# A change to a kernel

A Trainium2 kernel in raw Bass. Each change is traced through the code before it is run; then its result is given, and at the end why.

## The inputs

The reference program's inputs, by name, type and shape:

~~~text
dense_ctx: float32 [512, 16]
ids: int32 [512, 26]
tbl_0: float32 [12500, 32]
tbl_1: float32 [12500, 32]
tbl_2: float32 [1000, 32]
tbl_3: float32 [125000, 32]
tbl_4: float32 [12500, 32]
tbl_5: float32 [125000, 32]
tbl_6: float32 [1000, 32]
tbl_7: float32 [1000, 32]
tbl_8: float32 [12500, 32]
tbl_9: float32 [1000, 32]
tbl_10: float32 [1250, 32]
tbl_11: float32 [12500, 32]
tbl_12: float32 [125000, 32]
tbl_13: float32 [125000, 32]
tbl_14: float32 [1250, 32]
tbl_15: float32 [125000, 32]
tbl_16: float32 [1000, 32]
tbl_17: float32 [12500, 32]
tbl_18: float32 [1250, 32]
tbl_19: float32 [125000, 32]
tbl_20: float32 [12500, 32]
tbl_21: float32 [1250, 32]
tbl_22: float32 [125000, 32]
tbl_23: float32 [1250, 32]
tbl_24: float32 [1250, 32]
tbl_25: float32 [1250, 32]
W_top1: float32 [272, 512]
b_top1: float32 [512]
W_top2: float32 [512, 256]
b_top2: float32 [256]
W_top3: float32 [256, 1]
L0_rec_W1: float32 [128, 26, 26]
L0_rec_b1: float32 [128]
L0_rec_W2: float32 [128, 128, 26]
L0_rec_b2: float32 [128]
~~~

## The kernel

This version passes the check below.

~~~python
from contextlib import ExitStack
import numpy as np
import concourse.bass as bass
from concourse import mybir
F32 = mybir.dt.float32
I32 = mybir.dt.int32
ALU = mybir.AluOpType
ACT = mybir.ActivationFunctionType
P = 128
EMB = 32
FIELDS = 26
HALF = FIELDS // 2
SHIFTS = HALF // 2 + 1
WRAP = SHIFTS - 1
HPAIR = HALF * SHIFTS
PAIRS = 2 * HPAIR + 1
C1 = PAIRS - P
C, D = (0, 5), (5, 6)
JLOW = 11
def inside(group, first):
    f0, size = group
    rows = []
    for d in range(size):
        rows.append((first, f0, d, size - d))
        first += size - d
    return rows
PC = inside(C, HPAIR)
PD = inside(D, PC[-1][0] + 1)
PONE = PD[-1][0] + 1
PCD = PONE + 1
P11 = PCD + C[1] * D[1]
P12 = P11 + JLOW + 1
assert PONE == P - 1 and P12 + HALF == PAIRS
ONE = FIELDS
JW = FIELDS + 1
J1 = JW - JLOW
H = 128
BATCH = 512
TILES = BATCH // P
QUADS = 4
GROUPS = P // QUADS
GSTEP = 8
STEPS = GROUPS // GSTEP
GBANK = 4
NBANK = GBANK * QUADS
NSTEP = GSTEP * QUADS
GPROD = 4
PRODS = GROUPS // GPROD
COL_A = P + 64
COL_B = COL_A + HALF
PCOLS = COL_B + HALF + WRAP
M1 = 64 + HALF
CROSS = HALF * HALF
GRAM = J1 // 2
GSLOTS = 4
BANDS = [(64, 0, 4, 0), (96, 4, 4, 0), (0, 8, 3, 1), (32, 11, 2, 1)]
K1 = 96 + HALF
PARTS = [(0, 13, COL_A), (13, 23, COL_B), (23, 26, COL_B + 10)]
WARM = 24
D_CTX = 16
N_TOP1 = 512
N_TOP2 = 256
MT1 = N_TOP1 // P
MT2 = N_TOP2 // P
RING = [0, 1, 2, 3, 4, 5, 7]
SETUP = [("fold", j, 2) for j in range(0, FIELDS, 2)]
SETUP += [("ctA", x, min(3, HALF - x)) for x in range(0, HALF, 3)]
SETUP += [("ctB", x, min(3, HALF - x)) for x in range(0, HALF, 3)]
SETUP += [("v0", j, min(4, FIELDS - j)) for j in range(HALF, FIELDS, 4)]
SETUP += [("v1", x, min(4, J1 - 1 - x)) for x in range(0, J1 - 1, 4)]
SETUP += [("v0", j, min(4, HALF - j)) for j in range(0, HALF, 4)]
DONE = {kind: q + 1 for q, (kind, first, n) in enumerate(SETUP)}
FOLD_A = 1 + SETUP.index(("fold", HALF - 1, 2))
def dlrm_tower(nc, io, tables, out):
    with ExitStack() as ctx:
        def sb(name, shape, dt=F32):
            return ctx.enter_context(nc.sbuf_tensor(name, shape, dt))
        def sem(name):
            return ctx.enter_context(nc.semaphore(name))
        w1p = sb("w1p", [P, 2, PAIRS + 2 * CROSS])
        w1t = sb("w1t", [P, 2, 1 + GSLOTS, H])
        w2t = sb("w2t", [P, FIELDS, H])
        wt1 = sb("wt1", [P, 2, N_TOP1])
        wt1c = sb("wt1c", [D_CTX, N_TOP1])
        wt2 = sb("wt2", [P, MT1, N_TOP2])
        vec = sb("vec", [P, 9])
        dctx = sb("dctx", [D_CTX, BATCH])
        ident = sb("ident", [P, P])
        ones = sb("ones", [P, P])
        quad = sb("quad", [P, QUADS])
        b2x32 = sb("b2x32", [P, 1])
        w1s = sb("w1s", [P, PAIRS + 2 * CROSS])
        z1w = sb("z1w", [P, 1 + GSLOTS, H])
        ct = [sb(f"ct{s}", [P, HALF, HALF, HALF]) for s in range(2)]
        folded = sb("folded", [P, FIELDS, PAIRS])
        v0 = sb("v0", [P, FIELDS, H])
        v1 = sb("v1", [P, GRAM, H])
        idx = sb("idx", [P, TILES, FIELDS], I32)
        rows = [sb(f"rows{t}", [P, FIELDS, EMB]) for t in range(TILES)]
        prod = sb("prod", [P, GROUPS, PCOLS])
        diag = sb("diag", [P, GROUPS, JW, QUADS])
        t0 = sb("t0", [P, JW, P])
        t1 = sb("t1", [P, GRAM + GSLOTS, P])
        z = [sb(f"z{i}", [P, P]) for i in range(2)]
        h1 = sb("h1", [P, MT1, P])
        h2 = sb("h2", [P, MT2, P])
        y = sb("y", [1, BATCH])
        bank = [ctx.enter_context(nc.psum_tensor(f"bank{i}", [P, 512], F32)) for i in range(8)]
        Z1, Z2 = bank[0], bank[7]
        L1 = [bank[3], bank[4], bank[5], bank[7]]
        L2, L3 = bank[1], bank[0]
        factor = bank[6][:, 0:GROUPS * HALF].rearrange("p (g f) -> p g f", f=HALF)
        s_idx = [sem(f"s_idx{i}") for i in range(2)]
        s_got = [[sem(f"s_got{t}_{part}") for part in range(3)] for t in range(TILES)]
        s_w1p, s_w1t, s_w2, s_vec, s_wt = (sem(n) for n in ("s_w1p", "s_w1t", "s_w2", "s_vec", "s_wt"))
        s_ident = sem("s_ident")
        s_w1s = sem("s_w1s")
        s_z1w = sem("s_z1w")
        s_pad = sem("s_pad")
        s_dv = sem("s_dv")
        s_cross = sem("s_cross")
        s_su = sem("s_su")
        s_sf = sem("s_sf")
        s_turn = [sem(f"s_turn{i}") for i in range(3)]
        s_dup = sem("s_dup")
        s_fac = sem("s_fac")
        s_pa = sem("s_pa")
        s_pb = sem("s_pb")
        s_mom = sem("s_mom")
        s_e0 = sem("s_e0")
        s_eg = sem("s_eg")
        s_z1 = sem("s_z1")
        s_z2 = sem("s_z2")
        s_z1s = sem("s_z1s")
        s_z2s = sem("s_z2s")
        s_l1 = sem("s_l1")
        s_h1 = sem("s_h1")
        s_l2 = sem("s_l2")
        s_h2 = sem("s_h2")
        s_l3 = sem("s_l3")
        s_y = sem("s_y")
        s_out = sem("s_out")
        block = ctx.enter_context(nc.Block())
        @block.sync
        def _(sp):
            sp.dma_start(idx[:, 0, :], io["ids"][:, 0, :]).then_inc(s_idx[0], 16)
            sp.dma_start(w1p[:], io["w1p"]).then_inc(s_w1p, 16)
            sp.dma_start(idx[:, 1:TILES, :], io["ids"][:, 1:TILES, :]).then_inc(s_idx[1], 16)
            sp.dma_start(w2t[:, 0:HALF, :], io["w2t"][:, 0:HALF, :]).then_inc(s_w2, 16)
            sp.dma_start(wt1[:], io["W_top1"][0:2 * H, :].rearrange("(c p) n -> p c n", p=P)).then_inc(s_wt, 16)
            sp.dma_start(wt1c[:], io["W_top1"][2 * H:2 * H + D_CTX, :]).then_inc(s_wt, 16)
            sp.dma_start(wt2[:], io["W_top2"].rearrange("(c p) n -> p c n", p=P)).then_inc(s_wt, 16)
            sp.wait_ge(s_y, TILES)
            sp.dma_start(out.rearrange("(o b) c -> o (b c)", o=1), y[:]).then_inc(s_out, 16)
            sp.wait_ge(s_out, 16)
        @block.gpsimd
        def _(pool):
            nc.gpsimd.memset(ones[:], 1.0).then_inc(s_ident, 1)
            pool.wait_ge(s_ident, 1)
            nc.gpsimd.affine_select(out=ident[:], in_=ones[:], compare_op=ALU.is_equal, fill=0.0, base=0,
                                    pattern=[[-1, P]], channel_multiplier=1).then_inc(s_ident, 1)
            for t in range(TILES):
                if t < 2:
                    pool.wait_ge(s_idx[t], 16)
                for part, (f0, f1, _) in enumerate(PARTS):
                    for f in range(f0, f1):
                        pool.indirect_dma_start(
                            rows[t][:, f, :], None, tables[f],
                            bass.IndirectOffsetOnAxis(ap=idx[:, t, f:f + 1], axis=0)).then_inc(s_got[t][part], 16)
        @block.tensor
        def _(pe):
            pe.wait_ge(s_ident, 2)
            for _ in range(WARM):
                nc.tensor.matmul(bank[7][:, 0:P], ident[:], ident[:], start=True, stop=True)
            def make(q):
                kind, x0, n = SETUP[q]
                ps = bank[RING[q % len(RING)]]
                if q >= len(RING):
                    pe.wait_ge(s_sf, q - len(RING) + 1)
                if kind == "fold":
                    if x0 == 0:
                        pe.wait_ge(s_w1s, 1)
                        pe.wait_ge(s_w2, 32)
                    for i in range(n):
                        mm = nc.tensor.matmul(ps[:, i * PAIRS:(i + 1) * PAIRS], w2t[:, x0 + i, :], w1s[:, 0:PAIRS],
                                              start=True, stop=True)
                elif kind in ("ctA", "ctB"):
                    lo, c0 = (0, PAIRS) if kind == "ctA" else (HALF, PAIRS + CROSS)
                    for i in range(n):
                        mm = nc.tensor.matmul(ps[:, i * CROSS:(i + 1) * CROSS], w2t[:, lo + x0 + i, :],
                                              w1s[:, c0:c0 + CROSS], start=True, stop=True)
                elif kind == "v0":
                    if x0 in (0, HALF):
                        pe.wait_ge(s_cross, 2 if x0 else 3)
                    for i in range(n):
                        mm = nc.tensor.transpose(ps[:, i * H:(i + 1) * H], folded[:, x0 + i, 0:P], ident[:])
                elif kind == "v1":
                    for i in range(n):
                        mm = nc.tensor.transpose(ps[0:C1, i * H:(i + 1) * H], folded[:, JLOW + x0 + i, P:PAIRS], ident[:])
                mm.then_inc(s_su, 1)
            def moments(t):
                pe.wait_ge(s_pa, t + 1)
                for s in range(STEPS):
                    b0 = 3 * (s % 2)
                    if s == 1 and t:
                        pe.wait_ge(s_h1, t * MT1)
                    if s >= 2:
                        pe.wait_ge(s_e0, t * STEPS + s - 1)
                        pe.wait_ge(s_eg, t * STEPS + s - 1)
                    for g in range(GSTEP):
                        G = s * GSTEP + g
                        if G % GPROD == 0:
                            pe.wait_ge(s_pb, t * PRODS + G // GPROD + 1)
                        m0, a0 = bank[b0 + g // GBANK], (g % GBANK) * P
                        m1, a1 = bank[b0 + 2], g * J1 * QUADS
                        mov = diag[:, G, :, :].rearrange("p j r -> p (j r)")
                        nc.tensor.matmul(m0[:, a0:a0 + JW * QUADS], prod[:, G, 0:P], mov, start=True, stop=True)
                        mm = nc.tensor.matmul(m1[0:M1, a1:a1 + J1 * QUADS], prod[:, G, P:P + M1],
                                              mov[:, JLOW * QUADS:], start=True, stop=True)
                    mm.then_inc(s_mom, 1)
            def z2_low():
                for j in range(HALF):
                    nc.tensor.matmul(Z2[:, 0:P], v0[:, j, :], t0[:, j, :], start=j == 0, stop=False)
            def z2_high():
                for j in range(HALF, FIELDS):
                    nc.tensor.matmul(Z2[:, 0:P], v0[:, j, :], t0[:, j, :], start=False, stop=False)
                for x in range(GRAM):
                    k = slice(0, C1 if x == GRAM - 1 else 64 + C1)
                    mm = nc.tensor.matmul(Z2[:, 0:P], v1[k, x, :], t1[k, x, :], start=False, stop=x == GRAM - 1)
                mm.then_inc(s_z2, 1)
            def z1():
                nc.tensor.matmul(Z1[:, 0:P], z1w[:, 0, :], t0[:, ONE, :], start=True, stop=False)
                for x in range(GSLOTS):
                    mm = nc.tensor.matmul(Z1[:, 0:P], z1w[0:K1, 1 + x, :], t1[0:K1, GRAM + x, :], start=False,
                                          stop=x == GSLOTS - 1)
                mm.then_inc(s_z1, 1)
            def chunk(m):
                return slice(m * P, (m + 1) * P)
            def layer1(t):
                for m in range(MT1):
                    if m == MT1 - 1:
                        pe.wait_ge(s_z2s, t + 1)
                    nc.tensor.matmul(L1[m][:, 0:P], wt1c[:, chunk(m)], dctx[:, t * P:(t + 1) * P], start=True, stop=False)
                for m in range(MT1):
                    nc.tensor.matmul(L1[m][:, 0:P], wt1[:, 1, chunk(m)], z[1][:], start=False, stop=False)
                pe.wait_ge(s_z1s, t + 1)
                for m in range(MT1):
                    mm = nc.tensor.matmul(L1[m][:, 0:P], wt1[:, 0, chunk(m)], z[0][:], start=False, stop=True)
                    mm.then_inc(s_l1, 1)
            def layer2(t):
                if t < TILES - 1:
                    pe.wait_ge(s_e0, (t + 1) * STEPS + 3)
                for m in range(MT2):
                    for c in range(MT1):
                        if m == 0:
                            pe.wait_ge(s_h1, t * MT1 + c + 1)
                        mm = nc.tensor.matmul(L2[:, m * P:(m + 1) * P], wt2[:, c, chunk(m)], h1[:, c, :], start=c == 0,
                                              stop=c == MT1 - 1)
                mm.then_inc(s_l2, 1)
            def layer3(t):
                pe.wait_ge(s_h2, (t + 1) * MT2)
                for c in range(MT2):
                    mm = nc.tensor.matmul(L3[0:1, 0:P], vec[:, 7 + c:8 + c], h2[:, c, :], start=c == 0, stop=c == MT2 - 1)
                mm.then_inc(s_l3, 1)
            for q in range(len(SETUP)):
                make(q)
            pe.wait_ge(s_sf, len(SETUP))
            pe.wait_ge(s_pad, 1)
            pe.wait_ge(s_vec, 32)
            pe.wait_ge(s_wt, 48)
            for t in range(TILES):
                moments(t)
                if t:
                    layer2(t - 1)
                pe.wait_ge(s_e0, t * STEPS + STEPS)
                z2_low()
                if t:
                    layer3(t - 1)
                z2_high()
                pe.wait_ge(s_eg, t * STEPS + STEPS)
                if t:
                    pe.wait_ge(s_y, t)
                else:
                    pe.wait_ge(s_z1w, 1)
                z1()
                layer1(t)
            layer2(TILES - 1)
            layer3(TILES - 1)
        @block.scalar
        def _(act):
            act.dma_start(vec[:], io["vec"]).then_inc(s_vec, 16)
            act.dma_start(w2t[:, HALF:FIELDS, :], io["w2t"][:, HALF:FIELDS, :]).then_inc(s_w2, 16)
            act.dma_start(w1t[:], io["w1t"]).then_inc(s_w1t, 16)
            act.dma_start(dctx[:], io["dctx"]).then_inc(s_vec, 16)
            def take(q):
                kind, x0, n = SETUP[q]
                ps = bank[RING[q % len(RING)]]
                act.wait_ge(s_su, q + 1)
                if kind == "fold":
                    ins = nc.scalar.copy(folded[:, x0:x0 + n, :],
                                         ps[:, 0:n * PAIRS].rearrange("p (j q) -> p j q", q=PAIRS))
                elif kind in ("ctA", "ctB"):
                    ins = nc.scalar.copy(ct[kind == "ctB"][:, x0:x0 + n, :, :].rearrange("p x b a -> p (x b a)"),
                                         ps[:, 0:n * CROSS])
                elif kind == "v0":
                    ins = nc.scalar.copy(v0[:, x0:x0 + n, :], ps[:, 0:n * H].rearrange("p (j h) -> p j h", h=H))
                elif kind == "v1":
                    if x0 == 0:
                        act.wait_ge(s_pad, 1)
                    src = ps[0:C1, 0:n * H].rearrange("p (j h) -> p j h", h=H)
                    slot = x0 // 2
                    ins = nc.scalar.copy(v1[0:C1, slot:slot + (n + 1) // 2, :], src[:, 0:n:2, :])
                    if n > 1:
                        ins = nc.scalar.copy(v1[64:64 + C1, slot:slot + n // 2, :], src[:, 1:n:2, :])
                ins.then_inc(s_sf, 1)
            def evict(t):
                for s in range(STEPS):
                    b0 = 3 * (s % 2)
                    act.wait_ge(s_mom, t * STEPS + s + 1)
                    if s == 0 and t:
                        act.wait_ge(s_z1, t)
                    n0 = s * NSTEP
                    def low(p0, p, slots, js):
                        src = bank[b0 + 2][0:p, :].rearrange("p (g j r) -> p j g r", g=GSTEP, r=QUADS)[:, js]
                        dst = t1[p0:p0 + p, slots, n0:n0 + NSTEP].rearrange("p j (g r) -> p j g r", r=QUADS)
                        return nc.scalar.copy(dst, src)
                    low(0, C1, slice(0, GRAM), slice(0, J1, 2))
                    low(64, C1, slice(0, GRAM - 1), slice(1, J1 - 1, 2))
                    low(0, C1, slice(GRAM, GRAM + 1), slice(J1 - 1, J1))
                    for b in range(GSTEP // GBANK):
                        src = bank[b0 + b][:].rearrange("p (g j r) -> p j g r", g=GBANK, r=QUADS)[:, 0:JW]
                        n = n0 + b * NBANK
                        ins = nc.scalar.copy(t0[:, :, n:n + NBANK].rearrange("p j (g r) -> p j g r", r=QUADS), src)
                    ins.then_inc(s_e0, 1)
            def relu1(t):
                for m in range(MT1):
                    act.wait_ge(s_l1, t * MT1 + m + 1)
                    nc.scalar.activation(h1[:, m, :], L1[m][:, 0:P], ACT.Relu, bias=vec[:, 1 + m:2 + m]).then_inc(s_h1, 1)
            def relu2(t):
                act.wait_ge(s_l2, t + 1)
                for m in range(MT2):
                    nc.scalar.activation(h2[:, m, :], L2[:, m * P:(m + 1) * P], ACT.Relu,
                                         bias=vec[:, 5 + m:6 + m]).then_inc(s_h2, 1)
            def copy_y(t):
                act.wait_ge(s_l3, t + 1)
                nc.scalar.copy(y[0:1, t * P:(t + 1) * P].rearrange("p (r g) -> p r g", r=QUADS),
                               L3[0:1, 0:P].rearrange("p (g r) -> p r g", r=QUADS)).then_inc(s_y, 1)
            for q in range(len(SETUP)):
                take(q)
            act.wait_ge(s_vec, 32)
            for t in range(TILES):
                evict(t)
                if t:
                    relu2(t - 1)
                    copy_y(t - 1)
                act.wait_ge(s_z2, t + 1)
                nc.scalar.activation(z[1][:], Z2[:, 0:P], ACT.Identity, bias=b2x32[:, 0:1]).then_inc(s_z2s, 1)
                act.wait_ge(s_z1, t + 1)
                nc.scalar.copy(z[0][:], Z1[:, 0:P]).then_inc(s_z1s, 1)
                relu1(t)
            relu2(TILES - 1)
            copy_y(TILES - 1)
        @block.vector
        def _(dve):
            chain = [0]
            def link(ins):
                chain[0] += 1
                ins.then_inc(s_dv, 1)
            def linked():
                dve.wait_ge(s_dv, chain[0])
            link(nc.vector.memset(prod[:, :, PAIRS:COL_A], 0.0))
            link(nc.vector.memset(prod[:, :, PONE], 1.0))
            link(nc.vector.memset(quad[:], 0.0))
            link(nc.vector.memset(diag[:, :, ONE, :], 0.0))
            link(nc.vector.memset(v1[32:64, :, :], 0.0))
            linked()
            for r in range(QUADS):
                nc.vector.memset(quad[32 * r:32 * r + 32, r:r + 1], 1.0)
                link(nc.vector.memset(diag[32 * r:32 * r + 32, :, ONE, r], 1.0))
            dve.wait_ge(s_w1p, 16)
            nc.vector.tensor_tensor(w1s[:], w1p[:, 0, :], w1p[:, 1, :], ALU.add).then_inc(s_w1s, 1)
            link(nc.vector.memset(t1[:, GRAM:GRAM + GSLOTS, :], 0.0))
            link(nc.vector.memset(t1[32:64, 0:GRAM, :], 0.0))
            dve.wait_ge(s_vec, 32)
            nc.vector.tensor_scalar(b2x32[:], vec[:, 0:1], float(EMB), None, ALU.mult).then_inc(s_pad, 1)
            dve.wait_ge(s_w1t, 16)
            nc.vector.tensor_tensor(z1w[:], w1t[:, 0, :, :], w1t[:, 1, :, :], ALU.add).then_inc(s_z1w, 1)
            def fields_in(t, part):
                f0, f1, col = PARTS[part]
                n = f1 - f0
                dve.wait_ge(s_got[t][part], 16 * n)
                nc.vector.transpose(prod[:, :, col:col + n].rearrange("p g f -> p f g"),
                                    rows[t][:, f0:f1, :]).then_inc(s_turn[part], 1)
                dve.wait_ge(s_turn[part], t + 1)
                if part == 1:
                    dve.wait_ge(s_pa, t + 1)
                first = f0 % HALF
                nc.vector.tensor_copy(factor[:, :, first:first + n], prod[:, :, col:col + n]).then_inc(s_fac, 1)
                for r in range(QUADS):
                    nc.vector.tensor_scalar(diag[:, :, f0:f1, r], prod[:, :, col:col + n], quad[:, r:r + 1], None, ALU.mult)
            def half_a(t):
                if t:
                    dve.wait_ge(s_mom, t * STEPS)
                fields_in(t, 0)
                dve.wait_ge(s_fac, t * len(PARTS) + 1)
                products_a(nc.vector, prod, factor).then_inc(s_pa, 1)
            def half_b(t):
                fields_in(t, 1)
                nc.vector.tensor_copy(prod[:, :, COL_B + HALF:COL_B + HALF + WRAP],
                                      prod[:, :, COL_B:COL_B + WRAP]).then_inc(s_dup, 1)
                fields_in(t, 2)
                dve.wait_ge(s_dup, t + 1)
                dve.wait_ge(s_fac, (t + 1) * len(PARTS))
                for s in range(PRODS):
                    products_b(nc.vector, prod, factor, s * GPROD, GPROD).then_inc(s_pb, 1)
            def bands(t):
                if t:
                    dve.wait_ge(s_z1, t)
                for s in range(STEPS):
                    m1 = bank[3 * (s % 2) + 2]
                    dve.wait_ge(s_mom, t * STEPS + s + 1)
                    n = slice(s * NSTEP, (s + 1) * NSTEP)
                    for p0, b, nb, slot in BANDS:
                        ins = nc.vector.tensor_copy(
                            t1[p0:p0 + HALF, GRAM + slot:GRAM + slot + nb, n].rearrange("p j (g r) -> p j g r", r=QUADS),
                            m1[64:64 + HALF, :].rearrange(
                                "p (g j r) -> p j g r", g=GSTEP, r=QUADS)[:, HALF - JLOW + b:HALF - JLOW + b + nb])
                    ins.then_inc(s_eg, 1)
            def add(terms, second, last):
                if second:
                    linked()
                for dest, *term in terms:
                    if term[second] is not None:
                        ins = nc.vector.tensor_tensor(dest, dest, term[second], ALU.add)
                if last:
                    ins.then_inc(s_cross, 1)
                else:
                    link(ins)
            linked()
            dve.wait_ge(s_sf, FOLD_A)
            low = low_terms(folded)
            dve.wait_ge(s_sf, DONE["fold"])
            add(low, 0, False)
            add(low, 1, True)
            dve.wait_ge(s_sf, DONE["ctA"])
            cross = cross_a(folded, ct[0])
            add(cross, 0, False)
            add(cross, 1, True)
            half_a(0)
            dve.wait_ge(s_sf, DONE["ctB"])
            cross = cross_b(folded, ct[1])
            add(cross, 0, False)
            add(cross, 1, True)
            half_b(0)
            bands(0)
            for t in range(1, TILES):
                half_a(t)
                half_b(t)
                bands(t)
def with_dims(ap, *dims):
    return bass.AP(tensor=ap.tensor, offset=ap.offset, ap=[list(ap.ap[0])] + [list(d) for d in dims])
def weight(folded, j, pair, *dims):
    return with_dims(folded[:, j, pair:pair + 1], *[(dj * PAIRS + dp, n) for dj, dp, n in dims])
def low_terms(folded):
    terms = []
    nd = D[1]
    for col, o, d, n in PC:
        terms.append((weight(folded, D[0], col, (1, 0, nd), (0, 1, n)),
                      weight(folded, o + d, PCD + o * nd, (0, 1, nd), (1, nd, n)),
                      weight(folded, o, PCD + (o + d) * nd, (0, 1, nd), (1, nd, n)) if d else None))
    for col, o, d, n in PD:
        terms.append((weight(folded, 0, col, (1, 0, C[1]), (0, 1, n)),
                      weight(folded, o + d, PCD, (0, nd, C[1]), (1, 1, n)),
                      weight(folded, o, PCD + d, (0, nd, C[1]), (1, 1, n)) if d else None))
    e_src = (0, P12 - P11, 2)
    e_dst = (1, 0, 2)
    for col, o, d, n in PC + PD:
        terms.append((weight(folded, JLOW, col, e_dst, (0, 1, n)),
                      weight(folded, o + d, P11 + o, e_src, (1, 1, n)),
                      weight(folded, o, P11 + o + d, e_src, (1, 1, n)) if d else None))
    terms.append((weight(folded, JLOW, PCD, e_dst, (0, nd, C[1]), (0, 1, nd)),
                  weight(folded, D[0], P11, e_src, (0, 1, C[1]), (1, 0, nd)),
                  weight(folded, 0, P11 + D[0], e_src, (1, 0, C[1]), (0, 1, nd))))
    terms.append((weight(folded, JLOW, P11, e_dst, (0, 1, JLOW)),
                  weight(folded, 0, P11 + JLOW, e_src, (1, 0, JLOW)), None))
    terms.append((weight(folded, JLOW + 1, P12, (0, 1, JLOW)),
                  weight(folded, 0, P12 + JLOW + 1, (1, 0, JLOW)), None))
    return terms
def crossed(ct, x, a, *dims):
    return with_dims(ct[:, x, 0, a:a + 1], (HALF, HALF), *[(dx * HALF * HALF + da, n) for dx, da, n in dims])
def cross_a(folded, ct):
    def dest(col, *dims):
        return weight(folded, HALF, col, (1, 0, HALF), *dims)
    terms = []
    for col, o, d, n in PC + PD:
        terms.append((dest(col, (0, 1, n)), crossed(ct, o + d, o, (1, 1, n)),
                      crossed(ct, o, o + d, (1, 1, n)) if d else None))
    terms.append((dest(PCD, (0, D[1], C[1]), (0, 1, D[1])),
                  crossed(ct, D[0], 0, (0, 1, C[1]), (1, 0, D[1])),
                  crossed(ct, 0, D[0], (1, 0, C[1]), (0, 1, D[1]))))
    for x, col in ((JLOW, P11), (JLOW + 1, P12)):
        terms.append((dest(col, (0, 1, x + 1)), crossed(ct, x, 0, (0, 1, x + 1)), None))
        terms.append((dest(col, (0, 1, x)), None, crossed(ct, 0, x, (1, 0, x))))
    return terms
def cross_b(folded, ct):
    terms = []
    for d in range(SHIFTS):
        for i, n, up in ((0, HALF - d, d), (HALF - d, d, d - HALF)):
            if n:
                terms.append((weight(folded, 0, d * HALF + i, (1, 0, HALF), (0, 1, n)),
                              crossed(ct, i + up, i, (1, 1, n)), crossed(ct, i, i + up, (1, 1, n)) if d else None))
    return terms
def products_a(eng, prod, factor):
    def field(f, n=1):
        return prod[:, :, COL_A + f:COL_A + f + n]
    for col, o, d, n in PC + PD:
        eng.tensor_tensor(prod[:, :, col:col + n], factor[:, :, o:o + n], field(o + d, n), ALU.mult)
    eng.tensor_tensor(prod[:, :, PCD:P11].rearrange("p g (c d) -> p g c d", d=D[1]),
                      with_dims(factor[:, :, C[0]:], (HALF, GROUPS), (1, C[1]), (0, D[1])),
                      with_dims(field(D[0]), (PCOLS, GROUPS), (0, C[1]), (1, D[1])), ALU.mult)
    for x, col in ((JLOW, P11), (JLOW + 1, P12)):
        ins = eng.tensor_tensor(prod[:, :, col:col + x + 1], factor[:, :, 0:x + 1],
                                with_dims(field(x), (PCOLS, GROUPS), (0, x + 1)), ALU.mult)
    return ins
def products_b(eng, prod, factor, g0, groups):
    dst = prod[:, g0:g0 + groups, 0:HPAIR].rearrange("p g (d i) -> p g d i", i=HALF)
    left = with_dims(factor[:, g0:g0 + groups, :], (HALF, groups), (0, SHIFTS), (1, HALF))
    right = with_dims(prod[:, g0:g0 + groups, COL_B:COL_B + HALF], (PCOLS, groups), (1, SHIFTS), (1, HALF))
    return eng.tensor_tensor(dst, left, right, ALU.mult)
def pair_columns():
    cols = [None] * PAIRS
    for d in range(SHIFTS):
        for i in range(HALF):
            cols[d * HALF + i] = (HALF + i, HALF + (i + d) % HALF)
    for c, o, d, n in PC + PD:
        for i in range(n):
            cols[c + i] = (o + i, o + i + d)
    for c in range(C[1]):
        for d in range(D[1]):
            cols[PCD + c * D[1] + d] = (c, D[0] + d)
    for x, c in ((JLOW, P11), (JLOW + 1, P12)):
        for i in range(x + 1):
            cols[c + i] = (x, i)
    return cols
def layouts(inputs):
    f = {n: np.asarray(inputs[n]) for n in inputs if not n.startswith("tbl_")}
    W1, W2 = f["L0_rec_W1"], f["L0_rec_W2"]
    cols = pair_columns()
    w1p = np.zeros((P, 2, PAIRS + 2 * CROSS), np.float32)
    for c, pair in enumerate(cols):
        if pair is None:
            w1p[:, 0, c] = f["L0_rec_b1"]
            continue
        i, l = pair
        w1p[:, 0, c] = W1[:, i, l]
        if i != l:
            w1p[:, 1, c] = W1[:, l, i]
    ab, ba = W1[:, 0:HALF, HALF:FIELDS], W1[:, HALF:FIELDS, 0:HALF]
    w1p[:, 0, PAIRS:PAIRS + CROSS] = ab.transpose(0, 2, 1).reshape(P, CROSS)
    w1p[:, 1, PAIRS:PAIRS + CROSS] = ba.reshape(P, CROSS)
    w1p[:, 0, PAIRS + CROSS:] = ab.reshape(P, CROSS)
    w1p[:, 1, PAIRS + CROSS:] = ba.transpose(0, 2, 1).reshape(P, CROSS)
    w1t = np.zeros((P, 2, 1 + GSLOTS, H), np.float32)
    w1t[:, :, 0, :] = w1p[:, :, 0:P].transpose(2, 1, 0)
    w1t[0:C1, :, 1, :] = w1p[:, :, P:PAIRS].transpose(2, 1, 0)
    for p0, b, nb, slot in BANDS:
        for k in range(nb):
            w1t[p0:p0 + HALF, 0, 1 + slot + k, :] = ab[:, :, b + k].T
            w1t[p0:p0 + HALF, 1, 1 + slot + k, :] = ba[:, b + k, :].T
    vec = np.concatenate([f["L0_rec_b2"].reshape(1, P), f["b_top1"].reshape(MT1, P), f["b_top2"].reshape(MT2, P),
                          f["W_top3"].reshape(MT2, P)]).T
    return {
        "ids": f["ids"].reshape(TILES, P, FIELDS).transpose(1, 0, 2),
        "w1p": w1p,
        "w1t": w1t,
        "w2t": W2.transpose(1, 2, 0),
        "vec": vec,
        "dctx": f["dense_ctx"].reshape(TILES, QUADS, GROUPS, D_CTX).transpose(3, 0, 2, 1).reshape(D_CTX, BATCH),
        "W_top1": f["W_top1"],
        "W_top2": f["W_top2"],
    }
def kernel(**inputs):
    import concourse.bacc as _bacc
    from concourse.bass_utils import run_bass_kernel_spmd as _run
    nc = _bacc.Bacc("TRN2", target_bir_lowering=False, num_devices=1)
    laid = layouts(inputs)
    laid.update({f"tbl_{i}": np.asarray(inputs[f"tbl_{i}"]) for i in range(FIELDS)})
    arrays, aps = {}, {}
    for name, a in laid.items():
        a = np.ascontiguousarray(a)
        arrays[f"in_{name}_dram"] = a
        aps[name] = nc.dram_tensor(f"in_{name}_dram", a.shape, mybir.dt.from_np(a.dtype), kind="ExternalInput").ap()
    out = nc.dram_tensor("out_0_dram", (BATCH, 1), F32, kind="ExternalOutput").ap()
    dlrm_tower(nc, aps, [aps[f"tbl_{i}"] for i in range(FIELDS)], out)
    r = _run(nc, [arrays], core_ids=[0])
    return r.results[0]["out_0_dram"]
~~~

## The check

Each version is built for the chip and then run in the instruction-level simulator with its race detector on. The run must end, and the outputs must be finite and agree with the reference within bounds. A version can fail by a data race, a semaphore race, a deadlock, NaN or inf, wrong values, a read of memory that it has not written, or a refusal by the build. The simulator fills memory that was never written with NaN and refuses most reads of bytes that still belong to an earlier tile. The race detector takes semaphore waits and drains, with what follows from them, as order. Queue order serves between TensorE's matmuls and transposes, except in the row-tile case below; on another engine it does not order a compute instruction's write after an earlier compute instruction's read, whatever the distance. It also counts as data races, when nothing orders them, two engines on one PSUM bank and 32-partition quadrant, reads included; two matmuls from different row tiles of one tiling mode into one bank and quadrant; and two Pool instructions in which different Q7 cores both read or both write the same 16 partitions, the cores being counted from each operand's start partition. A wait on an engine's compute instruction covers its earlier compute instructions. Most reads of SBUF or PSUM bytes last written under another tensor's name are refused, padding included.

## Change 1, to the kernel above

~~~diff
--- before.py
+++ after.py
@@ -55,14 +55,22 @@
 GSLOTS = 4
 BANDS = [(64, 0, 4, 0), (96, 4, 4, 0), (0, 8, 3, 1), (32, 11, 2, 1)]
 K1 = 96 + HALF
-PARTS = [(0, 13, COL_A), (13, 23, COL_B), (23, 26, COL_B + 10)]
+ORDER = [2, 6, 7, 9, 0, 1, 3, 4, 5, 8, 10, 11, 12, 16, 13, 14, 15, 17, 18, 19, 20, 21, 22, 23, 24, 25]
+PARTS = [(0, 13, COL_A, 4), (13, 23, COL_B, 14), (23, 26, COL_B + 10, 23)]
+SMALL = [0, 1, 2, 3, 13]
+PICKS = [(0, 2), (2, 4), (4, 5)]
+CHUNKS = 8
+CROWS = P
+CBITS = 7
+CWIDTH = CHUNKS * EMB
+NEEDS = [2, 3, 3]
 WARM = 24
 D_CTX = 16
 N_TOP1 = 512
 N_TOP2 = 256
 MT1 = N_TOP1 // P
 MT2 = N_TOP2 // P
-RING = [0, 1, 2, 3, 4, 5, 7]
+RING = [0, 1, 2, 3, 4, 5]
 SETUP = [("fold", j, 2) for j in range(0, FIELDS, 2)]
 SETUP += [("ctA", x, min(3, HALF - x)) for x in range(0, HALF, 3)]
 SETUP += [("ctB", x, min(3, HALF - x)) for x in range(0, HALF, 3)]
@@ -70,7 +78,6 @@
 SETUP += [("v1", x, min(4, J1 - 1 - x)) for x in range(0, J1 - 1, 4)]
 SETUP += [("v0", j, min(4, HALF - j)) for j in range(0, HALF, 4)]
 DONE = {kind: q + 1 for q, (kind, first, n) in enumerate(SETUP)}
-FOLD_A = 1 + SETUP.index(("fold", HALF - 1, 2))
 def dlrm_tower(nc, io, tables, out):
     with ExitStack() as ctx:
         def sb(name, shape, dt=F32):
@@ -96,6 +103,17 @@
         v0 = sb("v0", [P, FIELDS, H])
         v1 = sb("v1", [P, GRAM, H])
         idx = sb("idx", [P, TILES, FIELDS], I32)
+        idt = sb("idt", [len(SMALL), BATCH], I32)
+        place = sb("place", [len(SMALL), BATCH], I32)
+        placef = sb("placef", [len(SMALL), BATCH])
+        place_of = sb("place_of", [P, 1], I32)
+        placef_of = sb("placef_of", [P, 1])
+        onehot = sb("onehot", [P, len(SMALL), BATCH])
+        small = sb("small", [P, len(SMALL), CWIDTH])
+        part_of = sb("part_of", [P, TILES, FIELDS], I32)
+        partf = sb("partf", [P, TILES, FIELDS])
+        chosen = sb("chosen", [P, TILES, len(SMALL), CHUNKS])
+        picked = sb("picked", [P, 2, CHUNKS, EMB])
         rows = [sb(f"rows{t}", [P, FIELDS, EMB]) for t in range(TILES)]
         prod = sb("prod", [P, GROUPS, PCOLS])
         diag = sb("diag", [P, GROUPS, JW, QUADS])
@@ -108,11 +126,22 @@
         bank = [ctx.enter_context(nc.psum_tensor(f"bank{i}", [P, 512], F32)) for i in range(8)]
         Z1, Z2 = bank[0], bank[7]
         L1 = [bank[3], bank[4], bank[5], bank[7]]
-        L2, L3 = bank[1], bank[0]
+        L2, L3 = bank[0], bank[0]
+        ARRIVE = [[(6, 0), (7, 0), (6, 0)], [(1, 0), (2, 0), (0, 256)]]
         factor = bank[6][:, 0:GROUPS * HALF].rearrange("p (g f) -> p g f", f=HALF)
         s_idx = [sem(f"s_idx{i}") for i in range(2)]
         s_got = [[sem(f"s_got{t}_{part}") for part in range(3)] for t in range(TILES)]
-        s_w1p, s_w1t, s_w2, s_vec, s_wt = (sem(n) for n in ("s_w1p", "s_w1t", "s_w2", "s_vec", "s_wt"))
+        s_w1p, s_w1t, s_vec, s_wt, s_idt, s_small = (sem(n) for n in ("s_w1p", "s_w1t", "s_vec", "s_wt", "s_idt", "s_small"))
+        s_w2 = [sem(f"s_w2{i}") for i in range(2)]
+        s_iota = sem("s_iota")
+        s_place = sem("s_place")
+        s_bc = sem("s_bc")
+        s_oh = sem("s_oh")
+        s_ch = sem("s_ch")
+        s_em = sem("s_em")
+        s_pick = sem("s_pick")
+        s_sum = sem("s_sum")
+        s_diag = sem("s_diag")
         s_ident = sem("s_ident")
         s_w1s = sem("s_w1s")
         s_z1w = sem("s_z1w")
@@ -145,8 +174,8 @@
         def _(sp):
             sp.dma_start(idx[:, 0, :], io["ids"][:, 0, :]).then_inc(s_idx[0], 16)
             sp.dma_start(w1p[:], io["w1p"]).then_inc(s_w1p, 16)
-            sp.dma_start(idx[:, 1:TILES, :], io["ids"][:, 1:TILES, :]).then_inc(s_idx[1], 16)
-            sp.dma_start(w2t[:, 0:HALF, :], io["w2t"][:, 0:HALF, :]).then_inc(s_w2, 16)
+            sp.dma_start(w2t[:, 0:HALF, :], io["w2t"][:, 0:HALF, :]).then_inc(s_w2[0], 16)
+            sp.dma_start(small[:], io["small"]).then_inc(s_small, 16)
             sp.dma_start(wt1[:], io["W_top1"][0:2 * H, :].rearrange("(c p) n -> p c n", p=P)).then_inc(s_wt, 16)
             sp.dma_start(wt1c[:], io["W_top1"][2 * H:2 * H + D_CTX, :]).then_inc(s_wt, 16)
             sp.dma_start(wt2[:], io["W_top2"].rearrange("(c p) n -> p c n", p=P)).then_inc(s_wt, 16)
@@ -159,28 +188,55 @@
             pool.wait_ge(s_ident, 1)
             nc.gpsimd.affine_select(out=ident[:], in_=ones[:], compare_op=ALU.is_equal, fill=0.0, base=0,
                                     pattern=[[-1, P]], channel_multiplier=1).then_inc(s_ident, 1)
+            nc.gpsimd.iota(place_of[:], pattern=[[0, 1]], base=0, channel_multiplier=1).then_inc(s_iota, 1)
             for t in range(TILES):
                 if t < 2:
                     pool.wait_ge(s_idx[t], 16)
-                for part, (f0, f1, _) in enumerate(PARTS):
-                    for f in range(f0, f1):
+                for part, (_, f1, _, g0) in enumerate(PARTS):
+                    for f in range(g0, f1):
                         pool.indirect_dma_start(
                             rows[t][:, f, :], None, tables[f],
                             bass.IndirectOffsetOnAxis(ap=idx[:, t, f:f + 1], axis=0)).then_inc(s_got[t][part], 16)
+                    pool.wait_ge(s_got[t][part], 16 * (f1 - g0))
         @block.tensor
         def _(pe):
             pe.wait_ge(s_ident, 2)
             for _ in range(WARM):
                 nc.tensor.matmul(bank[7][:, 0:P], ident[:], ident[:], start=True, stop=True)
+            def broadcast():
+                pe.wait_ge(s_place, 1)
+                for e in range(len(SMALL)):
+                    nc.tensor.matmul(bank[RING[e]][:], with_dims(ident[0:len(SMALL), e:e + 1], (0, P)), placef[:],
+                                     start=True, stop=True).then_inc(s_bc, 1)
+            def look_up(t):
+                if t == 0:
+                    pe.wait_ge(s_oh, len(SMALL))
+                    pe.wait_ge(s_small, 16)
+                else:
+                    pe.wait_ge(s_e0, (t - 1) * STEPS + 3)
+                    pe.wait_ge(s_eg, (t - 1) * STEPS + 3)
+                for pick, (e0, e1) in enumerate(PICKS):
+                    b, col = ARRIVE[t > 0][pick]
+                    if t == 0 and pick == 2:
+                        pe.wait_ge(s_pick, 1)
+                    for e in range(e0, e1):
+                        c = col + (e - e0) * CWIDTH
+                        mm = nc.tensor.matmul(bank[b][:, c:c + CWIDTH], onehot[:, e, t * P:(t + 1) * P], small[:, e, :],
+                                              start=True, stop=True)
+                    mm.then_inc(s_em, 1)
             def make(q):
                 kind, x0, n = SETUP[q]
                 ps = bank[RING[q % len(RING)]]
                 if q >= len(RING):
                     pe.wait_ge(s_sf, q - len(RING) + 1)
+                elif q < len(SMALL):
+                    pe.wait_ge(s_oh, q + 1)
                 if kind == "fold":
                     if x0 == 0:
                         pe.wait_ge(s_w1s, 1)
-                        pe.wait_ge(s_w2, 32)
+                        pe.wait_ge(s_w2[0], 16)
+                    if x0 + n > HALF:
+                        pe.wait_ge(s_w2[1], 16)
                     for i in range(n):
                         mm = nc.tensor.matmul(ps[:, i * PAIRS:(i + 1) * PAIRS], w2t[:, x0 + i, :], w1s[:, 0:PAIRS],
                                               start=True, stop=True)
@@ -200,6 +256,8 @@
                 mm.then_inc(s_su, 1)
             def moments(t):
                 pe.wait_ge(s_pa, t + 1)
+                pe.wait_ge(s_diag, (t + 1) * len(PARTS))
+                pe.wait_ge(s_pick, (t + 1) * len(PICKS))
                 for s in range(STEPS):
                     b0 = 3 * (s % 2)
                     if s == 1 and t:
@@ -262,16 +320,26 @@
                 for c in range(MT2):
                     mm = nc.tensor.matmul(L3[0:1, 0:P], vec[:, 7 + c:8 + c], h2[:, c, :], start=c == 0, stop=c == MT2 - 1)
                 mm.then_inc(s_l3, 1)
-            for q in range(len(SETUP)):
+            broadcast()
+            for q in range(DONE["fold"]):
                 make(q)
-            pe.wait_ge(s_sf, len(SETUP))
+            look_up(0)
+            for q in range(DONE["fold"], DONE["v1"]):
+                make(q)
+            pe.wait_ge(s_sf, DONE["v1"])
             pe.wait_ge(s_pad, 1)
-            pe.wait_ge(s_vec, 32)
-            pe.wait_ge(s_wt, 48)
             for t in range(TILES):
                 moments(t)
+                if t < TILES - 1:
+                    look_up(t + 1)
                 if t:
                     layer2(t - 1)
+                else:
+                    for q in range(DONE["v1"], len(SETUP)):
+                        make(q)
+                    pe.wait_ge(s_sf, len(SETUP))
+                    pe.wait_ge(s_vec, 32)
+                    pe.wait_ge(s_wt, 48)
                 pe.wait_ge(s_e0, t * STEPS + STEPS)
                 z2_low()
                 if t:
@@ -288,8 +356,10 @@
             layer3(TILES - 1)
         @block.scalar
         def _(act):
+            act.dma_start(idt[:], io["idt"]).then_inc(s_idt, 16)
+            act.dma_start(w2t[:, HALF:FIELDS, :], io["w2t"][:, HALF:FIELDS, :]).then_inc(s_w2[1], 16)
+            act.dma_start(idx[:, 1:TILES, :], io["ids"][:, 1:TILES, :]).then_inc(s_idx[1], 16)
             act.dma_start(vec[:], io["vec"]).then_inc(s_vec, 16)
-            act.dma_start(w2t[:, HALF:FIELDS, :], io["w2t"][:, HALF:FIELDS, :]).then_inc(s_w2, 16)
             act.dma_start(w1t[:], io["w1t"]).then_inc(s_w1t, 16)
             act.dma_start(dctx[:], io["dctx"]).then_inc(s_vec, 16)
             def take(q):
@@ -332,6 +402,13 @@
                         n = n0 + b * NBANK
                         ins = nc.scalar.copy(t0[:, :, n:n + NBANK].rearrange("p j (g r) -> p j g r", r=QUADS), src)
                     ins.then_inc(s_e0, 1)
+            def spread(t, part):
+                f0, f1, col, _ = PARTS[part]
+                act.wait_ge(s_turn[part], t + 1)
+                for r in range(QUADS):
+                    ins = nc.scalar.activation(diag[:, :, f0:f1, r], prod[:, :, col:col + f1 - f0], ACT.Identity,
+                                               scale=quad[:, r:r + 1])
+                ins.then_inc(s_diag, 1)
             def relu1(t):
                 for m in range(MT1):
                     act.wait_ge(s_l1, t * MT1 + m + 1)
@@ -345,19 +422,29 @@
                 act.wait_ge(s_l3, t + 1)
                 nc.scalar.copy(y[0:1, t * P:(t + 1) * P].rearrange("p (r g) -> p r g", r=QUADS),
                                L3[0:1, 0:P].rearrange("p (g r) -> p r g", r=QUADS)).then_inc(s_y, 1)
-            for q in range(len(SETUP)):
+            for q in range(DONE["v1"]):
                 take(q)
-            act.wait_ge(s_vec, 32)
+            for part in range(len(PARTS)):
+                spread(0, part)
             for t in range(TILES):
                 evict(t)
                 if t:
                     relu2(t - 1)
                     copy_y(t - 1)
+                else:
+                    for q in range(DONE["v1"], len(SETUP)):
+                        take(q)
+                    act.wait_ge(s_vec, 32)
+                if t < TILES - 1:
+                    spread(t + 1, 0)
                 act.wait_ge(s_z2, t + 1)
                 nc.scalar.activation(z[1][:], Z2[:, 0:P], ACT.Identity, bias=b2x32[:, 0:1]).then_inc(s_z2s, 1)
                 act.wait_ge(s_z1, t + 1)
                 nc.scalar.copy(z[0][:], Z1[:, 0:P]).then_inc(s_z1s, 1)
                 relu1(t)
+                if t < TILES - 1:
+                    spread(t + 1, 1)
+                    spread(t + 1, 2)
             relu2(TILES - 1)
             copy_y(TILES - 1)
         @block.vector
@@ -377,18 +464,57 @@
             for r in range(QUADS):
                 nc.vector.memset(quad[32 * r:32 * r + 32, r:r + 1], 1.0)
                 link(nc.vector.memset(diag[32 * r:32 * r + 32, :, ONE, r], 1.0))
+            dve.wait_ge(s_idt, 16)
+            link(nc.vector.tensor_scalar(place[:], idt[:], CROWS - 1, None, ALU.bitwise_and))
+            linked()
+            nc.vector.tensor_copy(placef[:], place[:]).then_inc(s_place, 1)
+            dve.wait_ge(s_iota, 1)
+            link(nc.vector.tensor_copy(placef_of[:], place_of[:]))
+            linked()
             dve.wait_ge(s_w1p, 16)
             nc.vector.tensor_tensor(w1s[:], w1p[:, 0, :], w1p[:, 1, :], ALU.add).then_inc(s_w1s, 1)
+            for e in range(len(SMALL)):
+                dve.wait_ge(s_bc, e + 1)
+                nc.vector.tensor_scalar(onehot[:, e, :], bank[RING[e]][:], placef_of[:, 0:1], None,
+                                        ALU.is_equal).then_inc(s_oh, 1)
+            dve.wait_ge(s_idx[0], 16)
+            dve.wait_ge(s_idx[1], 16)
+            link(nc.vector.tensor_scalar(part_of[:], idx[:], CBITS, None, ALU.logical_shift_right))
+            linked()
+            link(nc.vector.tensor_copy(partf[:], part_of[:]))
+            linked()
+            for c in range(CHUNKS):
+                nc.vector.tensor_scalar(chosen[:, :, 0:4, c], partf[:, :, 0:4], float(c), None, ALU.is_equal)
+                ins = nc.vector.tensor_scalar(chosen[:, :, 4, c], partf[:, :, HALF], float(c), None, ALU.is_equal)
+            ins.then_inc(s_ch, 1)
             link(nc.vector.memset(t1[:, GRAM:GRAM + GSLOTS, :], 0.0))
             link(nc.vector.memset(t1[32:64, 0:GRAM, :], 0.0))
             dve.wait_ge(s_vec, 32)
             nc.vector.tensor_scalar(b2x32[:], vec[:, 0:1], float(EMB), None, ALU.mult).then_inc(s_pad, 1)
             dve.wait_ge(s_w1t, 16)
             nc.vector.tensor_tensor(z1w[:], w1t[:, 0, :, :], w1t[:, 1, :, :], ALU.add).then_inc(s_z1w, 1)
+            def pick(t):
+                if t == 0:
+                    dve.wait_ge(s_ch, 1)
+                for i, (e0, e1) in enumerate(PICKS):
+                    n = e1 - e0
+                    b, col = ARRIVE[t > 0][i]
+                    dve.wait_ge(s_em, t * len(PICKS) + i + 1)
+                    if t or i:
+                        dve.wait_ge(s_sum, t * len(PICKS) + i)
+                    nc.vector.tensor_tensor(
+                        picked[:, 0:n, :, :],
+                        bank[b][:, col:col + n * CWIDTH].rearrange("p (f c k) -> p f c k", f=n, k=EMB),
+                        with_dims(chosen[:, t, e0, 0:1], (CHUNKS, n), (1, CHUNKS), (0, EMB)), ALU.mult).then_inc(s_pick, 1)
+                    dve.wait_ge(s_pick, t * len(PICKS) + i + 1)
+                    nc.vector.tensor_reduce(rows[t][:, SMALL[e0]:SMALL[e0] + n, :],
+                                            picked[:, 0:n, :, :].rearrange("p f c k -> p f k c"), mybir.AxisListType.X,
+                                            ALU.add).then_inc(s_sum, 1)
             def fields_in(t, part):
-                f0, f1, col = PARTS[part]
+                f0, f1, col, g0 = PARTS[part]
                 n = f1 - f0
-                dve.wait_ge(s_got[t][part], 16 * n)
+                dve.wait_ge(s_got[t][part], 16 * (f1 - g0))
+                dve.wait_ge(s_sum, t * len(PICKS) + NEEDS[part])
                 nc.vector.transpose(prod[:, :, col:col + n].rearrange("p g f -> p f g"),
                                     rows[t][:, f0:f1, :]).then_inc(s_turn[part], 1)
                 dve.wait_ge(s_turn[part], t + 1)
@@ -396,8 +522,6 @@
                     dve.wait_ge(s_pa, t + 1)
                 first = f0 % HALF
                 nc.vector.tensor_copy(factor[:, :, first:first + n], prod[:, :, col:col + n]).then_inc(s_fac, 1)
-                for r in range(QUADS):
-                    nc.vector.tensor_scalar(diag[:, :, f0:f1, r], prod[:, :, col:col + n], quad[:, r:r + 1], None, ALU.mult)
             def half_a(t):
                 if t:
                     dve.wait_ge(s_mom, t * STEPS)
@@ -413,10 +537,10 @@
                 dve.wait_ge(s_fac, (t + 1) * len(PARTS))
                 for s in range(PRODS):
                     products_b(nc.vector, prod, factor, s * GPROD, GPROD).then_inc(s_pb, 1)
-            def bands(t):
+            def bands(t, first=0, end=STEPS):
                 if t:
                     dve.wait_ge(s_z1, t)
-                for s in range(STEPS):
+                for s in range(first, end):
                     m1 = bank[3 * (s % 2) + 2]
                     dve.wait_ge(s_mom, t * STEPS + s + 1)
                     n = slice(s * NSTEP, (s + 1) * NSTEP)
@@ -437,23 +561,25 @@
                 else:
                     link(ins)
             linked()
-            dve.wait_ge(s_sf, FOLD_A)
+            dve.wait_ge(s_sf, DONE["fold"])
             low = low_terms(folded)
-            dve.wait_ge(s_sf, DONE["fold"])
             add(low, 0, False)
             add(low, 1, True)
             dve.wait_ge(s_sf, DONE["ctA"])
             cross = cross_a(folded, ct[0])
             add(cross, 0, False)
             add(cross, 1, True)
+            pick(0)
             half_a(0)
+            half_b(0)
             dve.wait_ge(s_sf, DONE["ctB"])
             cross = cross_b(folded, ct[1])
             add(cross, 0, False)
+            bands(0, 0, 2)
             add(cross, 1, True)
-            half_b(0)
-            bands(0)
+            bands(0, 2, STEPS)
             for t in range(1, TILES):
+                pick(t)
                 half_a(t)
                 half_b(t)
                 bands(t)
@@ -544,7 +670,12 @@
     return cols
 def layouts(inputs):
     f = {n: np.asarray(inputs[n]) for n in inputs if not n.startswith("tbl_")}
-    W1, W2 = f["L0_rec_W1"], f["L0_rec_W2"]
+    W1, W2 = f["L0_rec_W1"][:, ORDER][:, :, ORDER], f["L0_rec_W2"][:, :, ORDER]
+    ids = f["ids"][:, ORDER]
+    small = np.zeros((len(SMALL), CHUNKS * CROWS, EMB), np.float32)
+    for e, j in enumerate(SMALL):
+        table = np.asarray(inputs[f"tbl_{ORDER[j]}"])
+        small[e, 0:len(table)] = table
     cols = pair_columns()
     w1p = np.zeros((P, 2, PAIRS + 2 * CROSS), np.float32)
     for c, pair in enumerate(cols):
@@ -570,7 +701,9 @@
     vec = np.concatenate([f["L0_rec_b2"].reshape(1, P), f["b_top1"].reshape(MT1, P), f["b_top2"].reshape(MT2, P),
                           f["W_top3"].reshape(MT2, P)]).T
     return {
-        "ids": f["ids"].reshape(TILES, P, FIELDS).transpose(1, 0, 2),
+        "ids": ids.reshape(TILES, P, FIELDS).transpose(1, 0, 2),
+        "idt": ids[:, SMALL].T,
+        "small": small.reshape(len(SMALL), CHUNKS, CROWS, EMB).transpose(2, 0, 1, 3).reshape(CROWS, len(SMALL), CWIDTH),
         "w1p": w1p,
         "w1t": w1t,
         "w2t": W2.transpose(1, 2, 0),
@@ -584,13 +717,13 @@
     from concourse.bass_utils import run_bass_kernel_spmd as _run
     nc = _bacc.Bacc("TRN2", target_bir_lowering=False, num_devices=1)
     laid = layouts(inputs)
-    laid.update({f"tbl_{i}": np.asarray(inputs[f"tbl_{i}"]) for i in range(FIELDS)})
+    laid.update({f"tbl_{i}": np.asarray(inputs[f"tbl_{ORDER[i]}"]) for i in range(FIELDS) if i not in SMALL})
     arrays, aps = {}, {}
     for name, a in laid.items():
         a = np.ascontiguousarray(a)
         arrays[f"in_{name}_dram"] = a
         aps[name] = nc.dram_tensor(f"in_{name}_dram", a.shape, mybir.dt.from_np(a.dtype), kind="ExternalInput").ap()
     out = nc.dram_tensor("out_0_dram", (BATCH, 1), F32, kind="ExternalOutput").ap()
-    dlrm_tower(nc, aps, [aps[f"tbl_{i}"] for i in range(FIELDS)], out)
+    dlrm_tower(nc, aps, [aps.get(f"tbl_{i}") for i in range(FIELDS)], out)
     r = _run(nc, [arrays], core_ids=[0])
     return r.results[0]["out_0_dram"]
~~~

### Trace

1. The diff in order.
 - Constants: `ORDER`, `PARTS` with a gather start, `SMALL`, `PICKS`, `NEEDS`; `RING` loses bank 7 and becomes banks 0 to 5; `FOLD_A` goes.
 - Buffers: `idt`, `place`, `placef`, `place_of`, `placef_of`, `onehot`, `small`, `part_of`, `partf`, `chosen`, `picked`.
 - Banks: `L2` moves from bank 1 to bank 0; `ARRIVE` names banks 6, 7, 6 at t=0 and 1, 2, 0 (column 256) later.
 - Semaphores: `s_w2` is split in two; `s_idt`, `s_small`, `s_iota`, `s_place`, `s_bc`, `s_oh`, `s_ch`, `s_em`, `s_pick`, `s_sum`, `s_diag` are new.
 - Sync and scalar queues: DMAs reordered, `idt` and `small` loaded.
 - Pool: an `iota`, gathers only from `g0`, a wait after each part.
 - PE: `broadcast`, `look_up`, more waits in `make` and `moments`; the last `v0` group runs after `moments(0)`.
 - ACT: `spread` makes `diag`; `take` is split likewise.
 - DVE: one-hot and chunk masks, `pick`, `diag` writes removed, `half_b(0)` moved ahead of `cross_b`, `bands` split.
 - Host: the fields are permuted, small tables packed.

2. Space. The old tensors come to about 177,000 bytes per partition. The additions are 6,144 (`idt`, `place`, `placef`), 10,240 (`onehot`), 5,120 (`small`), 832, 640 and 2,048 bytes, about 25,000 in all. The total is near 202,000 against the roughly 208 KiB (212,992) that the Trainium skill's SBUF page gives as usable. It fits with about 11,000 bytes over.

3. Startup. Does anything read unwritten data? `idt` is covered by `s_idt` 16, `place` by `linked()`, `placef` by `s_place`. `place_of` comes from the Pool `iota` under `s_iota`, and `placef_of` is linked before use. The broadcast matmul takes `ident[0:5, e:e+1]` with step 0 as stationary and `placef` as moving, K=5, 512 output columns, one full bank. Ids masked to 0..127 are exact in fp32. All five operands are written first.

4. Banks 0 to 4 during the folds. DVE reads `bank[RING[e]]` after `s_bc` e+1 and raises `s_oh`. `make(q)` for q=0..4 waits `s_oh >= q+1`. For q=5 bank 5 is fresh. For q=6 `s_sf` 1 is asked. The fold writes are ordered after the DVE reads.

5. Folds. DONE values: fold is q 0..12, ctA 13..17, ctB 18..22, `v0` high 23..26, `v1` 27..30, `v0` low 31..34. So `DONE["fold"]`=13, `DONE["ctA"]`=18, `DONE["v1"]`=31, total 35. `w2t` high is covered by `pe.wait_ge(s_w2[1], 16)` once `x0 + n > HALF`: at x0=12, 14 > 13 holds. PE and ACT complete 13 folds and `s_sf` reaches 13.

6. `look_up(0)` is next on the PE queue: `look_up(0)` stands between `for q in range(DONE["fold"])` and `for q in range(DONE["fold"], DONE["v1"])`. It waits `s_oh` 5 and `s_small` 16, both met. pick 0 writes bank 6 columns 0..511 and raises `s_em` to 1. pick 1 writes bank 7 and raises it to 2. At pick 2 comes `if t == 0 and pick == 2: pe.wait_ge(s_pick, 1)`, since bank 6 is reused. Who raises `s_pick`?

7. Only `pick(t)` on DVE raises `s_pick`, in the multiply's `.then_inc(s_pick, 1)`. DVE order in the main body: `dve.wait_ge(s_sf, DONE["fold"])`, the two low adds, then `dve.wait_ge(s_sf, DONE["ctA"])`, `cross_a`, its two adds, and then `pick(0)`. So DVE must see `s_sf >= 18` before it raises `s_pick` to 1. Nothing earlier on DVE calls `pick`.

8. Can `s_sf` reach 18 without PE passing the wait? `s_sf` is raised only by `take(q)` on ACT, and `take(13)` waits `s_su >= 14`. `s_su` 14 comes from `make(13)`, the first ctA entry, which is behind `look_up(0)` on the PE queue. PE stands at `s_pick >= 1` with `s_pick`=0, ACT at `s_su >= 14` with `s_su`=13, DVE at `s_sf >= 18` with `s_sf`=13. The cycle is closed: PE → DVE → ACT → PE. The semaphore wait is a sequencer instruction in the queue, so the later matmuls do not get around it. The Pool and sync queues raise none of these three semaphores.

9. Does DVE reach that point at all, and is there an earlier fault? The mask chain waits `s_idx[0]` and `s_idx[1]`, both loaded. `chosen` is written in disjoint slices and its final `s_ch` covers them. `b2x32` and `z1w` have their DMA waits. The `low` adds wait `s_sf` 13. Pool gathers write fields `g0..f1` only: rows 4..12, 14..22, 23..25, disjoint from the rows of `SMALL`; `tables[f]` is never None there. No conflict is found before the stop.

10. Later places. After `moments(0)`, `look_up(1)` fills banks 1 and 2, then `make(31)` to `make(34)` use 31%6=1, 2, 3 and 4. `make(31)` waits `s_sf` 26 and `s_cross` 3, not `s_pick`, so it may overwrite bank 1 before `pick(1)` reads it. `make(33)` writes bank 3 on `s_sf` 28 alone while ACT may still evict step 3. `z1()` of t=0 writes bank 0 with no order against `pick(1)` reading bank 0. These are bank conflicts, but each sits behind the wait of step 6 and is never reached by the run.

11. Weighing. The bank conflicts of step 10 would count as data races if the run got there. The cycle of step 8 holds on every schedule, because all three waits are fixed by queue position and values, and it comes earlier in time. The build has no evident reason to refuse: operands are SBUF or PSUM reads legal for DVE, and Pool touches no PSUM. The expected first failure is a run that stops with PE, ACT and DVE waiting on one another in the first tile's look-up.

Verdict before the run: it deadlocks (chance of passing: 2 in 100).

### Result

The version deadlocked.

~~~text
DeadlockException: Deadlock detected!
simulate(): machine quiescent with 64 timeline(s) still parked — deadlock:
  core 0 I-1180: parked on SemWait { wait: SyncWait { sync_type: semaphore, id: 137, ant_name: Some("s_su"), wait_mode: sem_ge_imm, wait_value: Some(14), wait_reg: None }, receive_overhead_ns: 8 }
  core 0 I-1567: parked on SemWait { wait: SyncWait { sync_type: semaphore, id: 138, ant_name: Some("s_sf"), wait_mode: sem_ge_imm, wait_value: Some(18), wait_reg: None }, receive_overhead_ns: 7 }
[cut]
~~~

## Trying a fix

Steps 6 to 8 hold: I-1180 waits for `s_su` 14 and I-1567 for `s_sf` 18; the cut line is likely the tensor queue's `s_pick` 1. `look_up(0)` belongs after ctA, which `pick(0)` follows. Step 10's bank reuse needs ordering too, bank 0 in every later tile.

~~~diff
--- before.py
+++ after.py
@@ -128,5 +128,5 @@
         L1 = [bank[3], bank[4], bank[5], bank[7]]
         L2, L3 = bank[0], bank[0]
-        ARRIVE = [[(6, 0), (7, 0), (6, 0)], [(1, 0), (2, 0), (0, 256)]]
+        ARRIVE = [[(6, 0), (7, 0), (6, 0)], [(1, 0), (2, 0), (1, 0)]]
         factor = bank[6][:, 0:GROUPS * HALF].rearrange("p (g f) -> p g f", f=HALF)
         s_idx = [sem(f"s_idx{i}") for i in range(2)]
@@ -218,6 +218,6 @@
                 for pick, (e0, e1) in enumerate(PICKS):
                     b, col = ARRIVE[t > 0][pick]
-                    if t == 0 and pick == 2:
-                        pe.wait_ge(s_pick, 1)
+                    if pick == 2:
+                        pe.wait_ge(s_pick, t * len(PICKS) + 1)
                     for e in range(e0, e1):
                         c = col + (e - e0) * CWIDTH
@@ -322,8 +322,8 @@
                 mm.then_inc(s_l3, 1)
             broadcast()
-            for q in range(DONE["fold"]):
+            for q in range(DONE["ctA"]):
                 make(q)
             look_up(0)
-            for q in range(DONE["fold"], DONE["v1"]):
+            for q in range(DONE["ctA"], DONE["v1"]):
                 make(q)
             pe.wait_ge(s_sf, DONE["v1"])
@@ -331,9 +331,7 @@
             for t in range(TILES):
                 moments(t)
-                if t < TILES - 1:
-                    look_up(t + 1)
-                if t:
-                    layer2(t - 1)
-                else:
+                if t == 0:
+                    pe.wait_ge(s_e0, STEPS)
+                    pe.wait_ge(s_eg, STEPS - 1)
                     for q in range(DONE["v1"], len(SETUP)):
                         make(q)
@@ -341,4 +339,8 @@
                     pe.wait_ge(s_vec, 32)
                     pe.wait_ge(s_wt, 48)
+                if t < TILES - 1:
+                    look_up(t + 1)
+                if t:
+                    layer2(t - 1)
                 pe.wait_ge(s_e0, t * STEPS + STEPS)
                 z2_low()
~~~

The vector queue can now see `s_sf` 18 before the tensor queue asks for `s_pick` 1. The last `v0` entries use banks 1 to 4 after their evictions and before `look_up(1)`. The third pick reuses bank 1 after its first read, leaving bank 0 to the dense layers. The new `s_pick` waits need only `bands(t)` and `pick(t + 1)`, whose needs lie earlier on the tensor queue. A hidden race elsewhere is the remaining risk. Chance of passing: 85 in 100.

The patched version passed the check.

The pass confirms that the ring is gone and the patched version has no fault the check sees; it was not run on a chip. It cures the fault. The first try guessed the cut tensor line, marked likely. Given up: `look_up(0)` beside the first ctA entries, and `look_up(1)` ahead of the last `v0` entries. It now also stands behind `s_vec` and `s_wt`, more order than the banks need. No hunk was tested alone.

## Why change 1 failed

The rule comes from the code: each engine takes its waits in queue order, so a wait cannot be met by work queued behind it. Before the change PE's setup waits on the Vector engine's `s_cross` stood behind all the fold and ct entries that those adds need.

A chip would hang as well: the waits are unsatisfiable in any timing, which the Trainium skill's page on debugging hangs lists as a cause.

The trace in hindsight. The forecast was right, by the right cause; steps 6 to 8 decided it.

Recounted: 13 folds, `DONE["ctA"]` = 18, `DONE["v1"]` = 31, 35 entries; SBUF is 176,964 + 25,032 = 201,996 bytes.

The result settles that the build accepted the kernel, as step 11 expected. It does not settle the bank conflicts of step 10: the failing version stopped before them. They follow from its code (31 % 6 = 1 for `make(31)`, 33 % 6 = 3 for `make(33)`). For bank 0 step 10 names `z1()` of t=0; `z1()` of t=1 and 2, with `layer2(t - 1)` and `layer3(t - 1)`, has as little order against `pick(t + 1)`. The patched version orders the `make` entries by waits and takes the look-up off bank 0, and the race detector found nothing in it.

To carry over. When a new producer and consumer exchange is placed in the middle of queues that already feed each other, list for each new wait the instruction that raises it and every wait ahead of that instruction on its own engine, and follow these back to see whether one depends on work queued behind the new wait.
